# A change to a kernel

A Trainium2 kernel in raw Bass. Each change is traced through the code before it is run; then its result is given, and at the end why.

## The inputs

From the reference program:

~~~python
kernel_name = 'mk_metaformer_d1_conv_nchw256_r2_008c9d'
~~~

The reference program's inputs, by name, type and shape:

~~~text
x: float32 [4, 128, 32, 32]
L0_conv_qkv_cmp_w: float32 [128, 384]
L0_conv_qkv_cmp_b: float32 [384]
L0_conv_qkv_slc_w: float32 [128, 384]
L0_conv_qkv_slc_b: float32 [384]
L0_conv_cmpk_w1: float32 [2048, 256]
L0_conv_cmpk_b1: float32 [256]
L0_conv_cmpk_w2: float32 [256, 128]
L0_conv_cmpk_b2: float32 [128]
L0_conv_cmpv_w1: float32 [2048, 256]
L0_conv_cmpv_b1: float32 [256]
L0_conv_cmpv_w2: float32 [256, 128]
L0_conv_cmpv_b2: float32 [128]
L0_conv_pos_embed: float32 [1, 16, 128]
L0_conv_win_qkv_w: float32 [128, 384]
L0_conv_win_qkv_b: float32 [384]
L0_conv_win_proj_w: float32 [128, 128]
L0_conv_win_proj_b: float32 [128]
L0_conv_win_bias_table: float32 [169, 4]
L0_conv_proj_cmp_w: float32 [128, 128]
L0_conv_proj_cmp_b: float32 [128]
L0_conv_proj_slc_w: float32 [128, 128]
L0_conv_proj_slc_b: float32 [128]
L0_conv_gate_w1: float32 [128, 32]
L0_conv_gate_b1: float32 [32]
L0_conv_gate_w2: float32 [32, 3]
L0_conv_gate_b2: float32 [3]
L0_ffn_Wr: float32 [128, 8]
L0_ffn_br: float32 [8]
L0_ffn_ln_g: float32 [8, 128]
L0_ffn_ln_b: float32 [8, 128]
L0_ffn_W1: float32 [8, 128, 512]
L0_ffn_b1: float32 [8, 512]
L0_ffn_W2: float32 [8, 512, 128]
L0_ffn_b2: float32 [8, 128]
~~~

## The kernel

This version passes the check below. Parts that the changes do not touch are left out, as marked.

~~~python
import concourse.bass as bass
from concourse import mybir
from contextlib import ExitStack
F32 = mybir.dt.float32
U32 = mybir.dt.uint32
ALU = mybir.AluOpType
ACT = mybir.ActivationFunctionType
AX = mybir.AxisListType
B, C, H, W = 4, 128, 32, 32
N = H * W
NT = N // 128
HEADS, HD = 4, 32
SCALE = HD ** -0.5
KS = 4
NPOS = KS * KS
NBH = (H - KS) // 2 + 1
NB = NBH * NBH
M0, M1 = 128, NB - 128
NSEL = 16
NBLK = (H // KS) * (W // KS)
WS = 7
GRID = 5
WTOK = WS * WS
GH = C // 4
SIDE = 2 * WS - 1
NWIN = GRID * GRID
NPAIR = (NWIN + 1) // 2
NGRP = (NPAIR + 1) // 2
E, HF = 8, 512
HC = HF // 128
EPS_C, EPS_T = 1e-6, 1e-5
T_LAG = 2
NRING = T_LAG + 1
PSLOT = 6
O_LAG = 6
PW_LAG, OW_LAG = 2, 3
W_EARLY = 3
SEL_SP = 8
TOP_STEP = 3
SEL_STEP = NGRP-1
WPARTS = [(0, 10), (10, 10), (20, 5)]
ROW = C + 2
CAP = B * N + 128
NTILE = 2 * B * N // 128 + E
AHEAD = 2
NTAB = NTILE + 4
NPAD = NTAB - 2 * B * N // 128
ZROWS = 2 * B * N + (E + NPAD) * 128
O_B1, O_G, O_LB = HF, HF + HC, HF + HC + 1
W1X = HF + HC + 2
WPK = W1X + HC * C
TSTEP = 32
COLS = ["bq_c", "bk_c", "bv_c", "bq_s", "bk_s", "bv_s", "bq_w", "bk_w", "b1k0", "b1k1", "b1v0", "b1v1",
        "b2k", "gate_b1", "gate_b2", "br", "m0", "m1", "j", "j128"]
COL = {n: i for i, n in enumerate(COLS)}
COL_POS = len(COLS)
COL_DEST = COL_POS + NPOS
NCOL = COL_DEST + 2 * NT
ROW_BVW, ROW_B2V, ROW_PROJ, ROW_IOTA, ROW_BASE, ROW_STEP = 0, 128, 256, 640, 648, 656
NROW = ROW_STEP + TSTEP
def psum_plan(attention, tail, head):
    plan, uses, at = {}, [0] * 8, [0]
    def fill(*names, when=True, pair=False):
        if not when:
            return
        if pair and at[0] % 2:
            at[0] += 1
        for name in names:
            bank = at[0] % 8
            plan[name] = (bank, uses[bank])
            uses[bank] += 1
            at[0] += 1
    for s in "cs" if attention else "":
        for t in range(NT + T_LAG):
            if t < NT:
                fill(f"S{s}{t}a", f"S{s}{t}b", pair=True)
            if t >= NT and s == "c":
                fill(f"SW{t - NT}")
            if t == NT and s == "s":
                fill("xt0", "xt1", when=head)
            if t >= T_LAG:
                fill(f"T{s}{t - T_LAG}a", f"T{s}{t - T_LAG}b")
            if t == O_LAG:
                fill(f"O{s}0")
        if s == "c":
            fill("SW2", "qs0", "qs1", "imp", "Oc1")
            for g in range(PW_LAG, NGRP + OW_LAG):
                if W_EARLY <= g < NGRP:
                    fill(f"SW{g}")
                if 0 <= g - PW_LAG < NGRP:
                    fill(*(f"PW{p}" for p in pairs_of(g - PW_LAG)))
                if 0 <= g - OW_LAG < NGRP:
                    fill(f"OW{g - OW_LAG}")
                if g == SEL_STEP:
                    fill("ks", "vs")
            fill("vt")
    fill("xt0", "xt1", when=head and not attention)
    fill("Os1", *(f"pj{t}" for t in range(6)), when=tail)
    fill("xh0", "xh1", when=head)
    fill("pj6", "pj7", when=tail)
    fill("kc0", "kc1", "vc0", "vc1", "qc0", "qc1", "gh0", "gh1", "kw0", "kw1", "kw2", "qw0", "qw1", "qw2",
         "gz0", "gz1", "mk0", "mk1", "gt", when=head)
    fill("tt0", "tt1", when=tail)
    fill("mv0", when=head)
    fill("rl0", "rl1", when=tail)
    fill("vw0", "vw1", when=head)
    fill("rt", when=tail)
    fill(*(f"vw{g}" for g in range(2, NGRP)), "mv1", "k2", "v2", when=head)
    fill("rk", when=tail)
    return plan, uses
class Phase:
    def __init__(self, planned, base, turn=0):
        self.plan, self.uses = planned
        self.base, self.turn = base, turn
    def before(self, bank):
        return self.base[bank] + self.turn * self.uses[bank]
def pairs_of(g):
    return [p for p in (2 * g, 2 * g + 1) if p < NPAIR]
def pair_rows(p):
    return 64 * (len(windows_of(p)) - 1) + WTOK
def group_shape(g):
    return HEADS * len(pairs_of(g)), pair_rows(2 * g)
def windows_of(p):
    return [w for w in (2 * p, 2 * p + 1) if w < NWIN]
def build(nc, x, wqkv_c, wqkv_s, wqkv_w, w1k, w1v, w2k, w2v, gate_w1, gate_w2, projs, wr, fw1, fw2, fb1,
# ... lines 126 to 128 left out
    LINKS_FIRST, LINKS_MIDDLE = 7, 67
    def opening():
        return Phase(first, [0] * 8)
    def middle_one(b):
        return Phase(middle, first[1], b)
    def closing():
        return Phase(last_one, [first[1][k] + (B - 1) * middle[1][k] for k in range(8)])
    with ExitStack() as ctx:
        def sb(name, shape, dt=F32):
            return ctx.enter_context(nc.sbuf_tensor(name, shape, dt))
        def sem(name):
            return ctx.enter_context(nc.semaphore(name))
# ... lines 141 to 152 left out
        before = sb("before", [128, 128])
# ... lines 154 to 159 left out
        def col(name, p0=0, p1=128):
            return cols[p0:p1, COL[name]:COL[name] + 1]
# ... lines 162 to 185 left out
        v_sb = sb("v_sb", [128, 2, C])
# ... lines 187 to 191 left out
        R = sb("R", [128, 6192])
        PT = R[:, 0:2 * HEADS * PSLOT * 128].rearrange("p (a h n) -> p a h n", a=2, h=HEADS)
        pay = sb("pay", [128, 2, NT, ROW])
        at = [0]
        def part(n):
            at[0] += n
            return R[:, at[0] - n:at[0]]
        WIN = 2 * HEADS * WTOK
# ... lines 200 to 206 left out
        vselT = part(NSEL * NPOS)
# ... lines 208 to 242 left out
        Z = sb("Z", [128, NRING, HEADS])
# ... lines 244 to 267 left out
        ps = ctx.enter_context(nc.psum_tensor("ps", [128, 8 * 512], F32))
# ... lines 269 to 283 left out
        kbd_sel_ready, vselT_ready = sem("kbd_sel_ready"), sem("vselT_ready")
# ... lines 285 to 301 left out
        def bank(ph, name):
            k = ph.plan[name][0]
            return ps[:, 512 * k:512 * k + 512]
        def free_for(ph, name):
            k, n = ph.plan[name]
            return bank_read[k], ph.before(k) + n + 1
        def filled(ph, name):
            k, n = ph.plan[name]
            return bank_full[k], ph.before(k) + n + 1
        def copied(ph, name):
            k, n = ph.plan[name]
            return bank_read[k], ph.before(k) + n + 2
        def full_sem(ph, name):
            return bank_full[ph.plan[name][0]]
        def read_sem(ph, name):
            return bank_read[ph.plan[name][0]]
        def window(w):
            r, c = divmod(w, GRID)
            return WS * r, min(WS, H - WS * r), WS * c, min(WS, W - WS * c)
        def keys_to_blocks(eng, ops, ph, i):
            w0, nw = WPARTS[i]
            name = f"kw{i}"
            eng.wait_ge(zeroed, 7)
            eng.wait_ge(*filled(ph, name))
            for h in range(HEADS):
                p0, p1 = HD * h, HD * h + HD
                dst = kbdw[p0:p1, h, w0 * WTOK:(w0 + nw) * WTOK]
                src = bank(ph, name)[p0:p1, 0:nw * WTOK]
                if ops is nc.scalar:
                    last = ops.activation(dst, src, ACT.Identity, bias=col("bk_w", p0, p1))
                else:
                    last = ops.tensor_scalar(dst, src, col("bk_w", p0, p1), None, ALU.add)
            last.then_inc(read_sem(ph, name), 1)
        def hid(r):
            return ps[:, 512 * (2 + r % 2):512 * (2 + r % 2) + 512]
        def turned(r):
            return ps[:, 512 * (r % 2):512 * (r % 2) + C]
        def outputs(r):
            return ps[:, 512 * (4 + r % 2):512 * (4 + r % 2) + C]
# ... lines 341 to 367 left out
            def select_tokens(b):
                sp.wait_ge(xblk_ready, b + 1)
                sp.wait_ge(sel_ready, b + 1)
                sp.nop(nofuse=True)
                for i in range(SEL_SP):
                    idx = sp.value_load(topc[0:1, i:i + 1], min_val=0, max_val=NBLK - 1)
                    sp.dma_start(xg[:, i, :], xblk[:, bass.ds(idx, 1), :].rearrange("p a s -> p (a s)")).then_inc(xg_in, 16)
            def store_t(b):
                sp.wait_ge(t_ready, b + 1)
                sp.dma_start(t_d[bass.ds(b, 1), :, :].rearrange("a p n -> (a p) n") if not isinstance(b, int) else t_d[b, :, :],
                             r_P[:, 0:N]).then_inc(t_stored, 16)
# ... lines 379 to 400 left out
            def load_rows(i, k):
                row = sp.value_load(tab_i[0:1, 1, bass.ds(4 * i + k, 1)],
                                    min_val=0, max_val=E * CAP + (NPAD - 1) * 128)
                sp.dma_start(xrow[:, k, :], xs_d[bass.ds(row, 128), :]).then_inc(xrow_in[k], 16)
# ... lines 405 to 424 left out
        def _(pool):
# ... lines 426 to 438 left out
            def inverse_root(k):
                pool.wait_ge(var_ready, k + 1)
                gp.tensor_tensor(rstd[:, :], vpe[:, :], minus_half[:, :], ALU.pow).then_inc(rstd_ready, 1)
            def head(ph, b, norm):
                inverse_root(norm)
                pool.wait_ge(*copied(ph, "xh0"))
                pool.wait_ge(*copied(ph, "xh1"))
                pool.nop(nofuse=True)
                for wr in range(GRID):
                    nr = min(WS, H - WS * wr)
# ... lines 449 to 459 left out
            def windows(b):
                for g in range(NGRP + 1):
                    if g < NGRP:
                        n, np_ = group_shape(g)
                        pool.wait_ge(wmax_ready, b * NGRP + g + 1)
                        v = tw[g % 3][0:np_, 0:n * WTOK].rearrange("p (a m) -> p a m", m=WTOK)
                        gp.tensor_tensor(v, v, nmw[0:np_, g % 3, 0:n].unsqueeze(2).to_broadcast([np_, n, WTOK]),
                                         ALU.add).then_inc(wsub_ready, 1)
                    if g >= 1:
                        n, np_ = group_shape(g - 1)
                        k = (g - 1) % 3
                        pool.wait_ge(wrz_ready, b * NGRP + g)
                        v = ew[k][0:np_, 0:n * WTOK].rearrange("p (a m) -> p a m", m=WTOK)
                        gp.tensor_tensor(v, v, rZw[0:np_, k, 0:n].unsqueeze(2).to_broadcast([np_, n, WTOK]),
                                         ALU.mult).then_inc(wprob_ready, 1)
                    if g in (4, 5):
                        pool.wait_ge(sel_ready, b + 1)
                        pool.nop(nofuse=True)
                        n = (NSEL - SEL_SP) // 2
                        for i in range(SEL_SP + n * (g - 4), SEL_SP + n * (g - 3)):
                            idx = pool.value_load(topc[0:1, i:i + 1], min_val=0, max_val=NBLK - 1)
                            last = gp.tensor_copy(xg[:, i, :], xblk[:, bass.ds(idx, 1), :].rearrange("p a s -> p (a s)"))
                        last.then_inc(xg_ready, 1)
            def scatter_rows(b):
                for k in range(2):
                    pool.wait_ge(pay2_ready if k else pay_ready, b + 1)
                    pool.nop(nofuse=True)
                    for t in range(NT):
                        gp.indirect_dma_start(xs_d, bass.IndirectOffsetOnAxis(pos[:, NT * k + t:NT * k + t + 1], 0),
                                              pay[:, k, t, :], None).then_inc(scattered, 16)
            head(opening(), 0, 0)
            with pool.Fori(0, B - 1) as b:
# ... lines 492 to 496 left out
                pool.wait_ge(scattered, 16 * 2 * NT * (b + 1))
                pool.nop(nofuse=True)
                gp.memset(token[:, :], 0.0).then_inc(place_free, 1)
            windows(B - 1)
# ... lines 501 to 503 left out
            def weight_and_place(i, n):
                k, turn = n % 4, i + n // 4
                pool.wait_ge(xrow_in[k], 16 * turn + 16)
                if not isinstance(turn, int) or turn > 0:
                    pool.wait_ge(y_out[k], 16 * turn)
                pool.nop(nofuse=True)
                gp.tensor_copy(wd[:, k, :], xrow[:, k, C:C + 2]).then_inc(wd_ready, 1)
            def outputs_out(i):
                for r in range(4):
                    weight_and_place(i, r + 1)
                    pool.wait_ge(wd_ready, 4 * i + r + 1)
                    pool.wait_ge(y_ready, 4 * i + r + 3)
                    pool.nop(nofuse=True)
                    gp.indirect_dma_start(z_d, bass.IndirectOffsetOnAxis(wd[:, r, 1:2].bitcast(U32), 0),
                                          yrow[:, r, :], None).then_inc(y_out[r], 16)
# ... lines 519 to 523 left out
        def _(act):
            sc = nc.scalar
            def hidden_units(ph, name, a):
                h, bias = {"mk": (hk, "b1k"), "mv": (hv, "b1v")}[name]
                act.wait_ge(*filled(ph, f"{name}{a}"))
                sc.activation(h[:, a, :], bank(ph, f"{name}{a}")[:, 0:NB], ACT.Gelu,
                              bias=col(f"{bias}{a}")).then_inc(read_sem(ph, f"{name}{a}"), 1)
            def attention(ph, b):
                def exps(s, base, t, m):
                    act.wait_ge(max_ready, b * 2 * NT + base + t + 1)
                    for h in range(HEADS):
                        name = f"S{s}{t}{'ab'[h // 2]}"
                        last = sc.activation(Pb[t % NRING][:, h, 0:m], bank(ph, name)[:, (h % 2) * m:(h % 2) * m + m], ACT.Exp,
                                             bias=nmx[:, t % NRING, h:h + 1], accum_out=Z[:, t % NRING, h:h + 1])
                        if h % 2:
                            last.then_inc(read_sem(ph, name), 1)
                def second_chunk(s, t, m1):
                    name = f"T{s}{t}b"
                    act.wait_ge(*filled(ph, name))
                    dst = PT[0:m1, 1, :, 128 * (t % PSLOT):128 * (t % PSLOT) + 128]
                    src = bank(ph, name)[0:m1, :].rearrange("p (h n) -> p h n", h=HEADS)
                    if s == "c":
                        sc.activation(dst, src, ACT.Copy, accum_out=impacc[0:m1, 1, t:t + 1]).then_inc(read_sem(ph, name), 1)
                    else:
                        sc.activation(dst, src, ACT.Copy).then_inc(read_sem(ph, name), 1)
                act.wait_ge(t_stored, 16 * b + 16)
                for t in range(NT + T_LAG):
                    if t < NT:
                        exps("c", 0, t, NB)
                    if t >= T_LAG:
                        second_chunk("c", t - T_LAG, M1)
                for g in range(NGRP + OW_LAG):
                    if g < NGRP:
                        n, np_ = group_shape(g)
                        act.wait_ge(wsub_ready, b * NGRP + g + 1)
                        sc.activation(ew[g % 3][0:np_, 0:n * WTOK], tw[g % 3][0:np_, 0:n * WTOK], ACT.Exp)\
                          .then_inc(wexp_ready, 1)
                    if 0 <= g - PW_LAG < NGRP:
                        for p in pairs_of(g - PW_LAG):
                            np_ = pair_rows(p)
                            act.wait_ge(*filled(ph, f"PW{p}"))
                            sc.activation(ptw[0:WTOK, p % 4, :, 0:np_],
                                          bank(ph, f"PW{p}")[0:WTOK, :].rearrange("p (h n) -> p h n", h=HEADS)[:, :, 0:np_],
                                          ACT.Copy).then_inc(read_sem(ph, f"PW{p}"), 1)
                act.wait_ge(*filled(ph, "vt"))
                sc.activation(v_sb[:, :, :].rearrange("p a c -> p (a c)"), bank(ph, "vt")[:, 0:2 * C],
                              ACT.Copy).then_inc(read_sem(ph, "vt"), 1)
                for t in range(NT + T_LAG):
                    if t < NT:
                        exps("s", NT, t, 256)
                    if t >= T_LAG:
                        second_chunk("s", t - T_LAG, 128)
            def seam(ph, t, h):
                if t is not None:
                    sc.activation(x_res, x_tok[:, :, :], ACT.Copy).then_inc(xres_ready, 1)
                    act.wait_ge(xres_ready, t + 1)
                if h is not None:
                    for i in range(2):
                        act.wait_ge(*filled(ph, f"xt{i}"))
                        sc.activation(x_tok[:, 4 * i:4 * i + 4, :].rearrange("p t c -> p (t c)"), bank(ph, f"xt{i}"),
                                      ACT.Copy).then_inc(read_sem(ph, f"xt{i}"), 1)
                    for i in range(2):
                        act.wait_ge(*filled(ph, f"xh{i}"))
                        sc.activation(xhatT[:, 16 * i:16 * i + 16, :].rearrange("p r c -> p (r c)"), bank(ph, f"xh{i}"),
                                      ACT.Copy).then_inc(read_sem(ph, f"xh{i}"), 1)
                    for i in range(2):
                        act.wait_ge(*filled(ph, f"kc{i}"))
                        sc.activation(kcT[:, 16 * i:16 * i + 16, :].rearrange("p r c -> p (r c)"), bank(ph, f"kc{i}"),
                                      ACT.Identity, bias=col("bk_c")).then_inc(read_sem(ph, f"kc{i}"), 1)
                    for i in range(2):
                        act.wait_ge(*filled(ph, f"gh{i}"))
                        sc.activation(gh[:, 512 * i:512 * i + 512], bank(ph, f"gh{i}"), ACT.Gelu,
                                      bias=col("gate_b1")).then_inc(read_sem(ph, f"gh{i}"), 1)
                    keys_to_blocks(act, sc, ph, 1)
                    keys_to_blocks(act, sc, ph, 2)
                    for i in (0, 2):
                        w0, nw = WPARTS[i]
                        act.wait_ge(*filled(ph, f"qw{i}"))
                        sc.activation(qwT[:, w0 * WTOK:(w0 + nw) * WTOK], bank(ph, f"qw{i}")[:, 0:nw * WTOK],
                                      ACT.Identity, bias=col("bq_w")).then_inc(read_sem(ph, f"qw{i}"), 1)
                    for i in range(2):
                        act.wait_ge(*filled(ph, f"gz{i}"))
                        sc.activation(gz[0:3, 512 * i:512 * i + 512], bank(ph, f"gz{i}")[0:3, :], ACT.Identity,
                                      bias=col("gate_b2", 0, 3)).then_inc(read_sem(ph, f"gz{i}"), 1)
                    for a in range(2):
                        hidden_units(ph, "mk", a)
                    act.wait_ge(*filled(ph, "gt"))
                    sc.activation(ge[:, :, :].rearrange("p t g -> p (t g)"), bank(ph, "gt")[:, 0:3 * NT], ACT.Exp,
                                  scale=-1.0).then_inc(read_sem(ph, "gt"), 1)
                if t is not None:
                    for i in range(2):
                        act.wait_ge(*filled(ph, f"tt{i}"))
                        sc.activation(xtT[:, 512 * i:512 * i + 512], bank(ph, f"tt{i}"), ACT.Copy)\
                          .then_inc(read_sem(ph, f"tt{i}"), 1)
                if h is not None:
                    hidden_units(ph, "mv", 0)
                if t is not None:
                    for i in range(2):
                        act.wait_ge(*filled(ph, f"rl{i}"))
                        sc.activation(gr[0:E, 512 * i:512 * i + 512], bank(ph, f"rl{i}")[0:E, :], ACT.Identity,
                                      bias=col("br", 0, E)).then_inc(read_sem(ph, f"rl{i}"), 1)
                if t is not None:
                    act.wait_ge(xn_ready, 2 * t + 2)
                    sc.activation(pay[:, 1, :, 0:C], pay[:, 0, :, 0:C], ACT.Copy).then_inc(pay2_ready, 1)
                    act.wait_ge(ldif_ready, t + 1)
                    sc.activation(ldif[:, 1, :], ldif[:, 0, :], ACT.Exp).then_inc(lexp_ready, 1)
                if h is not None:
                    hidden_units(ph, "mv", 1)
# ... lines 632 to 644 left out
            def expert_weights(i, n):
                e = act.value_load(tab_i[0:1, 0, bass.ds(4 * i + n, 1)], min_val=0, max_val=E - 1)
                sc.activation(wx[:, n % 4, :], fw_sb[:, bass.ds(e, 1), 0:W1X].rearrange("p a n -> p (a n)"), ACT.Copy)\
                  .then_inc(wx_ready, 1)
            def hidden(r, n):
                act.wait_ge(h_full, n)
                for c in range(HC):
                    last = sc.activation(hT[:, r % 2, c, :], hid(r)[:, C * c:C * c + C], ACT.Gelu,
                                         bias=wx[:, r, O_B1 + c:O_B1 + c + 1])
                last.then_inc(h_ready, 1)
# ... lines 655 to 674 left out
        def _(dve):
# ... lines 676 to 684 left out
            def link(ins):
                links[1] += 1
                ins.then_inc(dve_done, 1)
                dve.wait_ge(dve_done, links[0] + links[1])
            def normalise(k, src, dst, eps, ready, started=None):
# ... lines 690 to 700 left out
                for t in range(NT):
                    last = ve.tensor_scalar(dst[:, t, :], src[:, t, :], mv[:, t, 0:1], rstd[:, t:t + 1],
                                            ALU.subtract, ALU.mult)
                    if t % 4 == 3:
                        last.then_inc(ready, 1)
            def queries(ph, name, bias):
                for i in range(2):
                    dve.wait_ge(*filled(ph, f"{name}{i}"))
                    ve.tensor_scalar(qT[:, 512 * i:512 * i + 512], bank(ph, f"{name}{i}"), col(bias), SCALE,
                                     ALU.add, ALU.mult).then_inc(read_sem(ph, f"{name}{i}"), 1)
            def branch_output(ph, s, i, dst):
                dve.wait_ge(*filled(ph, f"O{s}{i}"))
                ve.tensor_copy(dst[:, 512 * i:512 * i + 512], bank(ph, f"O{s}{i}")).then_inc(read_sem(ph, f"O{s}{i}"), 1)
            def attention(ph, b):
                def maxima(s, t, m):
                    dve.wait_ge(*filled(ph, f"S{s}{t}a"))
                    dve.wait_ge(*filled(ph, f"S{s}{t}b"))
                    k = ph.plan[f"S{s}{t}a"][0]
                    v = ps[:, 512 * k:512 * k + 1024].rearrange("p (a n) -> p a n", a=2)[:, :, 0:2 * m]
                    ve.tensor_reduce(nmx[:, t % NRING, :].rearrange("p (a h) -> p a h", a=2),
                                     v.rearrange("p a (h m) -> p a h m", h=2), AX.X, ALU.max, negate=True)\
                      .then_inc(max_ready, 1)
                def divide(s, t, m):
                    dve.wait_ge(*copied(ph, f"S{s}{t}b"))
                    link(ve.reciprocal(rZ[:, t % NRING, :], Z[:, t % NRING, :]))
                    for h in range(HEADS):
                        v = Pb[t % NRING][:, h, 0:m]
                        last = ve.tensor_scalar(v, v, rZ[:, t % NRING, h:h + 1],
                                                None, ALU.mult)
                    last.then_inc(prob_ready, 1)
                def first_chunk(s, t):
                    name = f"T{s}{t}a"
                    dve.wait_ge(*filled(ph, name))
                    dst = PT[:, 0, :, 128 * (t % PSLOT):128 * (t % PSLOT) + 128]
                    src = bank(ph, name).rearrange("p (h n) -> p h n", h=HEADS)
                    if s == "c":
                        ve.tensor_scalar(dst, src, 1.0, None, ALU.mult, ALU.add,
                                         accum_out=impacc[:, 0, t:t + 1]).then_inc(read_sem(ph, name), 1)
                    else:
                        ve.tensor_copy(dst, src).then_inc(read_sem(ph, name), 1)
                def window_scores(g):
                    n, np_ = group_shape(g)
                    k, m = g % 3, n * WTOK
                    dve.wait_ge(*filled(ph, f"SW{g}"))
                    if n > HEADS:
                        ve.scalar_tensor_tensor(
                            out=tw[k][0:np_, 0:m].rearrange("p (a m) -> p a m", a=2),
                            in0=bank(ph, f"SW{g}")[0:np_, 0:m].rearrange("p (a m) -> p a m", a=2), scalar=SCALE,
                            in1=wbias[0:np_, :, :].rearrange("p h m -> p (h m)").unsqueeze(1)
                            .to_broadcast([np_, 2, HEADS * WTOK]),
                            op0=ALU.mult, op1=ALU.add).then_inc(read_sem(ph, f"SW{g}"), 1)
                    else:
                        ve.scalar_tensor_tensor(
                            out=tw[k][0:np_, 0:m], in0=bank(ph, f"SW{g}")[0:np_, 0:m], scalar=SCALE,
                            in1=wbias[0:np_, :, :].rearrange("p h m -> p (h m)"),
                            op0=ALU.mult, op1=ALU.add).then_inc(read_sem(ph, f"SW{g}"), 1)
                    dve.wait_ge(*copied(ph, f"SW{g}"))
                    ve.tensor_reduce(nmw[0:np_, k, 0:n], tw[k][0:np_, 0:m].rearrange("p (a m) -> p a m", m=WTOK),
                                     AX.X, ALU.max, negate=True).then_inc(wmax_ready, 1)
                def window_sums(g):
                    n, np_ = group_shape(g)
                    k = (g) % 3
                    dve.wait_ge(wexp_ready, b * NGRP + g + 1)
                    link(ve.tensor_reduce(Zw[0:np_, k, 0:n],
                                          ew[k][0:np_, 0:n * WTOK].rearrange("p (a m) -> p a m", m=WTOK),
                                          AX.X, ALU.add))
                    ve.reciprocal(rZw[0:np_, k, 0:n], Zw[0:np_, k, 0:n]).then_inc(wrz_ready, 1)
                def tiles(s, m, dst):
                    for t in range(NT + T_LAG):
                        if t < NT:
                            maxima(s, t, m)
                        if 1 <= t <= NT:
                            divide(s, t - 1, m)
                        if t >= T_LAG:
                            first_chunk(s, t - T_LAG)
                        if t >= NT and s == "c":
                            window_scores(t - NT)
                        if t == O_LAG + 1:
                            branch_output(ph, s, 0, dst)
                dve.wait_ge(bias_in, 32)
                tiles("c", NB, ocT)
                dve.wait_ge(*copied(ph, f"Tc{NT - 1}a"))
                dve.wait_ge(*copied(ph, f"Tc{NT - 1}b"))
                ve.tensor_reduce(impcol[:, 0:1], impacc[:, 0, :], AX.X, ALU.add)
                ve.tensor_reduce(impcol[0:M1, 1:2], impacc[0:M1, 1, :], AX.X, ALU.add).then_inc(impcol_ready, 1)
                window_sums(0)
                window_scores(2)
                queries(ph, "qs", "bq_s")
                window_sums(1)
                def top_blocks():
                    dve.wait_ge(*filled(ph, "imp"))
                    ve.tensor_copy(imprun[0:1, 0, :], bank(ph, "imp")[0:1, 0:NB]).then_inc(read_sem(ph, "imp"), 1)
                    dve.wait_ge(*copied(ph, "imp"))
                    dve.nop(nofuse=True)
                    link(ve.max(top[0:1, 0:8], imprun[0:1, 0, :]))
                    dve.nop(nofuse=True)
                    ve.max_index(topi[0:1, 0:8], top[0:1, 0:8], imprun[0:1, 0, :])
                    link(ve.match_replace(imprun[0:1, 1, :], top[0:1, 0:8], imprun[0:1, 0, :], -1.0))
                    dve.nop(nofuse=True)
                    link(ve.max(top[0:1, 8:16], imprun[0:1, 1, :]))
                    dve.nop(nofuse=True)
                    link(ve.max_index(topi[0:1, 8:16], top[0:1, 8:16], imprun[0:1, 1, :]))
                    ve.tensor_scalar(topc[0:1, :], topi[0:1, :], float(NBLK - 1), None, ALU.min).then_inc(sel_ready, 1)
                branch_output(ph, "c", 1, ocT)
                def flip(name, bias):
                    dve.wait_ge(*filled(ph, name))
                    ve.tensor_scalar(kdup[:, :, :, :],
                                     bank(ph, name)[:, 0:NSEL * NPOS].rearrange("p (k s) -> p k s", s=NPOS)
                                     .unsqueeze(2).to_broadcast([128, NSEL, 2, NPOS]),
                                     col(bias), None, ALU.add).then_inc(read_sem(ph, name), 1)
                    dve.wait_ge(*copied(ph, name))
                    link(ve.transpose(kflip[:, :, :, :].rearrange("p k a s -> p (k a s)"),
                                      kdup[:, :, :, :].rearrange("p k a s -> p (k a s)")))
                    link(ve.tensor_scalar(khalf[:, :, :], kflip[:, :, 0, :], col("m0"), None, ALU.mult))
                def selected_keys():
                    flip("ks", "bk_s")
                    for h in range(HEADS):
                        p0, p1 = HD * h, HD * h + HD
                        last = ve.scalar_tensor_tensor(
                            out=kbd[p0:p1, h, :].rearrange("p (k i) -> p k i", i=NPOS), in0=kflip[p0:p1, :, 1, :],
                            scalar=col("m1", p0, p1), in1=khalf[p0:p1, :, :], op0=ALU.mult, op1=ALU.add)
                    last.then_inc(kbd_sel_ready, 1)
                    dve.wait_ge(kbd_sel_ready, b + 1)
                def selected_values():
                    flip("vs", "bv_s")
                    ve.scalar_tensor_tensor(
                        out=vselT[:, :].rearrange("p (k i) -> p k i", i=NPOS), in0=kflip[:, :, 1, :],
                        scalar=col("m1"), in1=khalf[:, :, :], op0=ALU.mult, op1=ALU.add).then_inc(vselT_ready, 1)
                for g in range(PW_LAG, NGRP + OW_LAG):
                    if W_EARLY <= g < NGRP:
                        window_scores(g)
                    if W_EARLY <= g <= NGRP:
                        window_sums(g - 1)
                    if g == TOP_STEP:
                        top_blocks()
                    if 0 <= g - OW_LAG < NGRP:
                        q = g - OW_LAG
                        dve.wait_ge(*filled(ph, f"OW{q}"))
                        for w in range(4 * q, min(4 * q + 4, NWIN)):
                            r0, nr, c0, ncol = window(w)
                            last = ve.tensor_copy(
# ... lines 842 to 844 left out
                        last.then_inc(read_sem(ph, f"OW{q}"), 1)
                    if g == SEL_STEP + 1:
                        selected_keys()
                    if g == SEL_STEP + 2:
                        selected_values()
                tiles("s", 256, osT)
# ... lines 851 to 865 left out
            def values(ph):
                for g in range(NGRP):
                    n = min(4, NWIN - 4 * g)
                    dve.wait_ge(*filled(ph, f"vw{g}"))
                    ve.tensor_tensor(vw[:, 4 * g:4 * g + n, :],
                                     bank(ph, f"vw{g}")[0:WTOK, 0:n * C].rearrange("p (w c) -> p w c", c=C),
                                     rows[0:WTOK, ROW_BVW:ROW_BVW + C].unsqueeze(1).to_broadcast([WTOK, n, C]),
                                     ALU.add).then_inc(read_sem(ph, f"vw{g}"), 1)
            def rows_of_picks(ph):
                dve.wait_ge(*filled(ph, "rk"))
                ve.tensor_tensor(rkb[:, :, :], bank(ph, "rk")[:, 0:NT * E].rearrange("p (t e) -> p t e", e=E),
                                 rows[:, ROW_BASE:ROW_BASE + E].unsqueeze(1).to_broadcast([128, NT, E]),
                                 ALU.add).then_inc(read_sem(ph, "rk"), 1)
                ve.tensor_copy(cum[:, 0, :], cum[:, NT, :])
                dve.wait_ge(*copied(ph, "rk"))
                for i in range(2):
                    last = ve.tensor_tensor(oneh[:, i, :, :], oneh[:, i, :, :], rkb[:, :, :], ALU.mult)
                link(last)
                link(ve.tensor_reduce(posf[:, :, :], oneh[:, :, :, :], AX.X, ALU.add))
                ve.tensor_copy(pos[:, :], posf[:, :, :].rearrange("p k t -> p (k t)")).then_inc(pay_ready, 1)
            def seam(ph, t_, h, norm):
# ... lines 887 to 895 left out
                if h is not None:
# ... lines 897 to 903 left out
                    for i in range(2):
                        dve.wait_ge(*filled(ph, f"vc{i}"))
                        ve.tensor_scalar(vcT[:, 16 * i:16 * i + 16, :].rearrange("p r c -> p (r c)"), bank(ph, f"vc{i}"),
                                         col("bv_c"), None, ALU.add).then_inc(read_sem(ph, f"vc{i}"), 1)
                    queries(ph, "qc", "bq_c")
                    keys_to_blocks(dve, ve, ph, 0)
                    dve.wait_ge(*filled(ph, "qw1"))
                    w0, nw = WPARTS[1]
                    ve.tensor_scalar(qwT[:, w0 * WTOK:(w0 + nw) * WTOK], bank(ph, "qw1")[:, 0:nw * WTOK],
                                     col("bq_w"), None, ALU.add).then_inc(read_sem(ph, "qw1"), 1)
                if t_ is not None:
                    for t in range(4, NT):
                        dve.wait_ge(*copied(ph, f"pj{t}"))
# ... lines 917 to 930 left out
                if t_ is not None:
# ... lines 932 to 934 left out
                    dve.wait_ge(*copied(ph, "rt"))
                    dve.nop(nofuse=True)
                    for t in range(NT):
                        last = ve.max(lmax[:, t, :], lg[:, t, :])
# ... lines 939 to 979 left out
            def step(ins):
                done[0] += 1
                ins.then_inc(table_step, 1)
                dve.wait_ge(table_step, done[0])
# ... lines 984 to 1003 left out
            def expert_input(i, n):
                r = n % 4
                dve.wait_ge(wx_ready, 4 * i + n + 1)
                dve.wait_ge(tr_full, 4 * i + n + 1)
                ve.tensor_scalar(xe[:, r % 2, :], turned(r), wx[:, r, O_G:O_G + 1], wx[:, r, O_LB:O_LB + 1],
                                 ALU.mult, ALU.add).then_inc(xe_ready, 1)
            def tiles4(i):
                for r in range(4):
                    expert_input(i, r + AHEAD)
                    e = dve.value_load(tab_i[0:1, 0, bass.ds(4 * i + r, 1)], min_val=0, max_val=E - 1)
                    dve.wait_ge(y_full, 4 * i + r + 1)
                    ve.tensor_tensor(yb[:, r % 2, :], outputs(r), b2_all[:, bass.ds(e * C, C)], ALU.add).then_inc(yb_ready, 1)
                    dve.wait_ge(wd_ready, 4 * i + r + 1)
                    if not isinstance(i, int):
                        dve.wait_ge(y_out[r], 16 * i)
                    dve.wait_ge(yb_ready, 4 * i + r + 1)
                    ve.tensor_scalar(yrow[:, r, :], yb[:, r % 2, :], wd[:, r, 0:1], None, ALU.mult).then_inc(y_ready, 1)
# ... lines 1021 to 1034 left out
        def _(pe):
            mm, tr = nc.tensor.matmul, nc.tensor.transpose
            def transposes(ph, name, srcs, k, m):
                pe.wait_ge(*free_for(ph, name))
                for j, src in enumerate(srcs):
                    last = tr(bank(ph, name)[0:m, k * j:k * j + k], src, ident[0:k, 0:k])
                last.then_inc(full_sem(ph, name), 1)
            def project(ph, name, weights, rhs, n, m=128):
                pe.wait_ge(*free_for(ph, name))
                dst = bank(ph, name)[0:m, 0:n]
                mm(dst, weights, rhs, start=True, stop=True).then_inc(full_sem(ph, name), 1)
            def pixels(i):
                return xhatT[:, 16 * i:16 * i + 16, :]
            def pixels(i):
                return xhatT[:, 16 * i:16 * i + 16, :]
            def branch_output(ph, s, i, chunks):
                for k in "ab":
                    pe.wait_ge(*copied(ph, f"T{s}{4 * i + 3}{k}"))
                name = f"O{s}{i}"
                pe.wait_ge(*free_for(ph, name))
                for t0, t1 in ((0, 4),) if i == 0 else ((4, PSLOT), (PSLOT, NT)):
                    o, n = 128 * (t0 % PSLOT), 128 * (t1 - t0)
                    for a, m in enumerate(chunks):
                        for h in range(HEADS):
                            last = mm(bank(ph, name)[HD * h:HD * h + HD, 128 * (t0 - 4 * i):128 * (t1 - 4 * i)],
                                      v_sb[0:m, a, HD * h:HD * h + HD], PT[0:m, a, h, o:o + n],
                                      start=(a == 0), stop=(a == 1))
                last.then_inc(full_sem(ph, name), 1)
            def window_scores(ph, g):
                pe.wait_ge(*free_for(ph, f"SW{g}"))
                for i, p in enumerate(pairs_of(g)):
                    for j, w in enumerate(windows_of(p)):
                        last = mm(bank(ph, f"SW{g}")[64 * j:64 * j + WTOK, HEADS * WTOK * i:HEADS * WTOK * (i + 1)],
                                  qwT[:, WTOK * w:WTOK * w + WTOK], kbdw[:, :, WTOK * w:WTOK * w + WTOK],
                                  start=True, stop=True)
                last.then_inc(full_sem(ph, f"SW{g}"), 1)
            def image_by_tokens(ph, h):
                pe.wait_ge(x_in, h * 16 + 16)
                for i in range(2):
                    transposes(ph, f"xt{i}", [x_sb[:, 512 * i + 128 * j:512 * i + 128 * j + 128] for j in range(4)], 128, 128)
            def window_values(ph, gs):
                for g in gs:
                    pe.wait_ge(*free_for(ph, f"vw{g}"))
                    for w in range(4 * g, min(4 * g + 4, NWIN)):
                        last = mm(bank(ph, f"vw{g}")[0:WTOK, C * (w % 4):C * (w % 4) + C], xwin[:, w, :],
                                  qkvw_sb[:, 2 * C:3 * C], start=True, stop=True)
                    last.then_inc(full_sem(ph, f"vw{g}"), 1)
            def value_layer(ph, a):
                pe.wait_ge(*free_for(ph, f"mv{a}"))
                for s in range(NPOS):
                    r, c = divmod(s, KS)
                    last = mm(bank(ph, f"mv{a}")[:, 0:NB],
                              w1v_sb[:, s, C * a:C * a + C], vcT[:, r:r + 2 * NBH - 1:2, c:c + 2 * NBH - 1:2],
                              start=(s == 0), stop=(s == NPOS - 1))
                last.then_inc(full_sem(ph, f"mv{a}"), 1)
            def branches_by_tokens(ph, ts):
                for t in ts:
                    name = f"pj{t}"
                    pe.wait_ge(*free_for(ph, name))
                    for i, src in enumerate((ocT[:, 128 * t:128 * t + 128], osT[:, 128 * t:128 * t + 128],
                                             owT[:, 128 * t:128 * t + 128])):
                        last = mm(bank(ph, name)[:, C * i:C * i + C], src, proj_sb[:, i, :], start=True, stop=True)
                    last.then_inc(full_sem(ph, name), 1)
            def attention(ph, b, following):
                def tiles(s, base, chunks):
                    mk = sum(chunks)
                    for t in range(NT + T_LAG):
                        if t < NT:
                            for k in range(2):
                                name = f"S{s}{t}{'ab'[k]}"
                                pe.wait_ge(*free_for(ph, name))
                                mm(bank(ph, name)[:, 0:2 * mk], qT[:, 128 * t:128 * t + 128],
                                   kbd[:, 2 * k:2 * k + 2, 0:mk], start=True, stop=True).then_inc(full_sem(ph, name), 1)
                        if t >= NT and s == "c":
                            window_scores(ph, t - NT)
                        if t == NT and s == "s" and following is not None:
                            image_by_tokens(ph, following)
                        q = t - T_LAG
                        if q >= 0:
                            pe.wait_ge(prob_ready, b * 2 * NT + base + q + 1)
                            for a, m in enumerate(chunks):
                                name = f"T{s}{q}{'ab'[a]}"
                                transposes(ph, name, [Pb[q % NRING][:, h, M0 * a:M0 * a + m] for h in range(HEADS)], 128, m)
                        if t == O_LAG:
                            branch_output(ph, s, 0, chunks)
                tiles("c", 0, (M0, M1))
                window_scores(ph, 2)
                pe.wait_ge(tail_in, 64)
                for i in range(2):
                    project(ph, f"qs{i}", qkvs_sb[:, 0:C], pixels(i), 512)
                pe.wait_ge(impcol_ready, b + 1)
                pe.wait_ge(*free_for(ph, "imp"))
                mm(bank(ph, "imp")[0:1, 0:M0], impcol[:, 0:1], ident[:, :], start=True, stop=True)
                mm(bank(ph, "imp")[0:1, M0:NB], impcol[0:M1, 1:2], ident[0:M1, 0:M1], start=True, stop=True)\
                    .then_inc(full_sem(ph, "imp"), 1)
                branch_output(ph, "c", 1, (M0, M1))
                for g in range(PW_LAG, NGRP + OW_LAG):
                    if W_EARLY <= g < NGRP:
                        window_scores(ph, g)
                    if 0 <= g - PW_LAG < NGRP:
                        q = g - PW_LAG
                        pe.wait_ge(wprob_ready, b * NGRP + q + 1)
                        for i, p in enumerate(pairs_of(q)):
                            np_ = pair_rows(p)
                            pe.wait_ge(*free_for(ph, f"PW{p}"))
                            pe.nop(nofuse=True)
                            for h in range(HEADS):
                                o = (HEADS * i + h) * WTOK
                                last = tr(bank(ph, f"PW{p}")[0:WTOK, 128 * h:128 * h + np_],
                                          ew[q % 3][0:np_, o:o + WTOK], ident[0:np_, 0:np_])
                            last.then_inc(full_sem(ph, f"PW{p}"), 1)
                    if 0 <= g - OW_LAG < NGRP:
                        q = g - OW_LAG
                        pe.wait_ge(*free_for(ph, f"OW{q}"))
                        for i, p in enumerate(pairs_of(q)):
                            pe.wait_ge(*copied(ph, f"PW{p}"))
                            pe.nop(nofuse=True)
                            for j, w in enumerate(windows_of(p)):
                                for h in range(HEADS):
# ... lines 1154 to 1156 left out
                        last.then_inc(full_sem(ph, f"OW{q}"), 1)
                    if g == SEL_STEP:
                        pe.wait_ge(xg_in, 16 * SEL_SP * (b + 1))
                        pe.wait_ge(xg_ready, 2 * b + 2)
                        for name, k in (("ks", 1), ("vs", 2)):
                            project(ph, name, qkvs_sb[:, C * k:C * k + C],
                                    xg[:, :, :].rearrange("p k s -> p (k s)"), NSEL * NPOS)
                pe.wait_ge(vselT_ready, b + 1)
                transposes(ph, "vt", [vselT[:, 128 * a:128 * a + 128] for a in range(2)], 128, 128)
                for i in range(2):
                    pe.wait_ge(*copied(ph, f"qs{i}"))
                pe.nop(nofuse=True)
                pe.wait_ge(kbd_sel_ready, b + 1)
                pe.wait_ge(*copied(ph, "vt"))
                tiles("s", NT, (128, 128))
            def seam(ph, t_, h):
                if h is not None and t_ is None:
                    image_by_tokens(ph, h)
                if t_ is not None:
                    branch_output(ph, "s", 1, (128, 128))
                    pe.wait_ge(*copied(ph, "Oc1"))
                    pe.wait_ge(*copied(ph, "Os1"))
                    pe.wait_ge(*copied(ph, f"OW{NGRP - 1}"))
                    branches_by_tokens(ph, range(6))
                if h is not None:
# ... lines 1182 to 1289 left out
            def turn_rows(r, loaded):
                pe.wait_ge(xrow_in[r], loaded)
                tr(turned(r), xrow[:, r, 0:C], ident[:, :]).then_inc(tr_full, 1)
            def first_layer(r, n):
                pe.wait_ge(xe_ready, n)
                for c in range(HC):
                    last = mm(hid(r)[:, C * c:C * c + C], wx[:, r, C * c:C * c + C], xe[:, r % 2, :], start=True, stop=True)
                last.then_inc(h_full, 1)
# ... lines 1298 to 1322 left out
def kernel(**inputs):
# ... lines 1324 to 1328 left out
    def put(name, v):
        v = v.reshape(-1)
        cols[:v.size, COL[name]] = v
    L = C // NPOS
# ... lines 1333 to 1385 left out
    aps = {k: nc.dram_tensor(k, v.shape, F32, kind="ExternalInput").ap() for k, v in arrays.items()}
    out = nc.dram_tensor("out", (B, C, N), F32, kind="ExternalOutput").ap()
    for name, shape in (("xs_d", (E * CAP + NPAD * 128, ROW)), ("z_d", (ZROWS, C)), ("t_d", (B, 128, N))):
        aps[name] = nc.dram_tensor(name, shape, F32, kind="Internal").ap()
# ... lines 1390 to 1393 left out
~~~

## The check

Each version is built for the chip and then run in the instruction-level simulator with its race detector on. The run must end, and the outputs must be finite and agree with the reference within bounds. A version can fail by a data race, a semaphore race, a deadlock, NaN or inf, wrong values, a read of memory that it has not written, or a refusal by the build. The simulator fills memory that was never written with NaN and refuses most reads of bytes that still belong to an earlier tile.

## Change 1, to the kernel above

~~~diff
--- before.py
+++ after.py
@@ -36,7 +36,7 @@
 PW_LAG, OW_LAG = 2, 3
 W_EARLY = 3
 SEL_SP = 8
-TOP_STEP = 3
+TOP_STEP = 4
 SEL_STEP = NGRP-1
 WPARTS = [(0, 10), (10, 10), (20, 5)]
 ROW = C + 2
~~~

### Trace

1. The diff has one hunk. `TOP_STEP` goes from 3 to 4. Its only printed use is `if g == TOP_STEP: top_blocks()` in the Vector engine's `attention`. The move concerns the read of PSUM tile `imp`, the increment of its `bank_read`, the buffers `imprun`, `top`, `topi`, `topc`, and `sel_ready`. `psum_plan` and the PE code do not use the name.

2. Constants: NWIN = 25, NPAIR = 13, NGRP = 7, SEL_STEP = 6. The loop `for g in range(PW_LAG, NGRP + OW_LAG)` runs g = 2 to 9. Before the change the Vector order is: g=3: `window_scores(3)`, `window_sums(2)`, `top_blocks()`, OW0 copies; g=4: `window_scores(4)`, and so on. After it, g=3 has no `top_blocks`, and g=4 is `window_scores(4)`, `window_sums(3)`, `top_blocks()`, OW1 copies.

3. Which banks are involved? `fill` gives banks round robin, `bank = at[0] % 8`. For the middle plan, branch "c":
 - t=0: S 0,1; t=1: 2,3; t=2: S 4,5 and T 6,7; t=3: 8 to 11; t=4: 12 to 15; t=5: 16 to 19.
 - t=6: S 20,21, T 22,23, Oc0 24; t=7: the pair rule skips 25, S 26,27, T 28,29.
 - t=8: SW0 30, T 31,32; t=9: SW1 33, T 34,35.
 - Then SW2 36, qs0 37, qs1 38, imp 39, Oc1 40.
 - g=2: PW0 41, PW1 42. g=3: SW3 43, PW2 44, PW3 45, OW0 46. g=4: SW4 47.
 So imp is position 39, bank 7, and SW4 is position 47, bank 7 again. Nothing between them takes bank 7.

4. Counts on bank 7: the uses at 7, 15, 23, 31 are n = 0 to 3, imp is n = 4, SW4 is n = 5. `free_for(SW4)` is `ph.before(k) + n + 1` = before + 6. `copied(imp)` is before + 4 + 2 = before + 6. The two are the same value of the same semaphore, so SW4 is free exactly when imp has been read. The remaining constant 1 is the same in both formulas and cancels.

5. Who supplies that increment? Only `ve.tensor_copy(imprun[0:1, 0, :], bank(ph, "imp")...).then_inc(read_sem(ph, "imp"), 1)`, the first copy in `top_blocks`. Each earlier tile of bank 7 has its own increment, already counted in n. No later tile of bank 7 can give one before SW4 is filled.

6. Does PE reach SW4 before that read? At g=3 PE fills SW3 (43, bank 3, after T at 35, which is read), PW2 and PW3 and OW0 (46, bank 6, after qs1 at 38, read by `queries`). None needs imp read. At g=4 its first line is `window_scores(ph, g)`, which begins `pe.wait_ge(*free_for(ph, f"SW{g}"))`: it needs before + 6 on bank 7 and stands at before + 5.

7. Does the Vector engine reach `top_blocks` without SW4? At g=3 it does `window_scores(3)`, `window_sums(2)` and the OW0 copies, all of which can be met. At g=4, `W_EARLY <= 4 < 7`, so `window_scores(4)` runs first with `dve.wait_ge(*filled(ph, f"SW{g}"))`. PE increments that full semaphore only after its matmuls into SW4, which stand behind the wait of step 6. `top_blocks()` comes after this wait in the Vector stream. The Trainium skill's architecture overview says that each engine has its own instruction stream and meets the others only through semaphores, so the later copy cannot pass the blocked wait.

8. Could the old order show the same cycle? With TOP_STEP 3 the imp copy stands in g=3, before `window_scores(4)`. PE filled imp before its loop, so the copy runs and bank 7 becomes free. The cycle is therefore new with this change.

9. Other places: `sel_ready` is awaited by SP's `select_tokens` and by Pool at g = 4 and 5 in `windows`. Pool's wait comes after its work for group 4 and the multiply for group 3, so it adds further waiters but no earlier failure. `imprun` and `topc` are never touched before the stall, so no race comes first. The left-out lines of the Vector engine's `attention` are the OW copy operands, which do not bear on the cycle.

10. Forecast: in the first image PE waits on bank 7 for imp's read, while the Vector engine waits for SW4 ahead of that read. The cycle does not depend on timing and holds on every schedule. No fault is found that would be met before it, so the run should stall.

Verdict before the run: it deadlocks (chance of passing: 2 in 100).

### Result

The version deadlocked.

~~~text
DeadlockException: Deadlock detected!
simulate(): machine quiescent with 25 timeline(s) still parked — deadlock:
  Core 0: PE waits for ACT, ACT waits for PL, PL waits for DVE, DVE waits for PE.
  The program has branches, so an instruction said to be still to come may never run.
  Core 0: PE is stuck at I-4548 (Matmult, kernel.py:1067): bank_read7 (Sem115) is 9 and must be >= 10. ACT I-1546 (Activation, kernel.py:546) adds 1 on each pass of its loop, and ACT is stuck in that loop at I-1643; 31 more inst
~~~

## Why change 1 failed

Another version passed the same check. Against the failing version (the hunks that bear on the fault; 10 others are left out):

~~~diff
--- before.py
+++ after.py
@@ -34,10 +34,9 @@
 PSLOT = 6
 O_LAG = 6
 PW_LAG, OW_LAG = 2, 3
-W_EARLY = 3
+W_EARLY = 2
 SEL_SP = 8
-TOP_STEP = 4
-SEL_STEP = NGRP-1
+SEL_STEP = NGRP-2
 WPARTS = [(0, 10), (10, 10), (20, 5)]
 ROW = C + 2
 CAP = B * N + 128
@@ -78,14 +77,16 @@
                 fill(f"SW{t - NT}")
             if t == NT and s == "s":
                 fill("xt0", "xt1", when=head)
+            if t == T_LAG and s == "s":
+                fill("vt")
             if t >= T_LAG:
                 fill(f"T{s}{t - T_LAG}a", f"T{s}{t - T_LAG}b")
             if t == O_LAG:
                 fill(f"O{s}0")
         if s == "c":
-            fill("SW2", "qs0", "qs1", "imp", "Oc1")
-            for g in range(PW_LAG, NGRP + OW_LAG):
-                if W_EARLY <= g < NGRP:
+            fill("qs0", "qs1", "imp", "Oc1")
+            for g in range(W_EARLY, NGRP + OW_LAG):
+                if g < NGRP:
                     fill(f"SW{g}")
                 if 0 <= g - PW_LAG < NGRP:
                     fill(*(f"PW{p}" for p in pairs_of(g - PW_LAG)))
@@ -801,6 +799,7 @@
                     dve.nop(nofuse=True)
                     link(ve.max_index(topi[0:1, 8:16], top[0:1, 8:16], imprun[0:1, 1, :]))
                     ve.tensor_scalar(topc[0:1, :], topi[0:1, :], float(NBLK - 1), None, ALU.min).then_inc(sel_ready, 1)
+                top_blocks()
                 branch_output(ph, "c", 1, ocT)
                 def flip(name, bias):
                     dve.wait_ge(*filled(ph, name))
@@ -826,13 +825,11 @@
                     ve.scalar_tensor_tensor(
                         out=vselT[:, :].rearrange("p (k i) -> p k i", i=NPOS), in0=kflip[:, :, 1, :],
                         scalar=col("m1"), in1=khalf[:, :, :], op0=ALU.mult, op1=ALU.add).then_inc(vselT_ready, 1)
-                for g in range(PW_LAG, NGRP + OW_LAG):
-                    if W_EARLY <= g < NGRP:
+                for g in range(W_EARLY, NGRP + OW_LAG):
+                    if g < NGRP:
                         window_scores(g)
-                    if W_EARLY <= g <= NGRP:
+                    if g <= NGRP:
                         window_sums(g - 1)
-                    if g == TOP_STEP:
-                        top_blocks()
                     if 0 <= g - OW_LAG < NGRP:
                         q = g - OW_LAG
                         dve.wait_ge(*filled(ph, f"OW{q}"))
~~~

The rule is in the code: `free_for` and `copied` both count reads of a bank. In the attention plan `imp` is position 39 and `SW4` position 47, both bank 7, with n = 4 and n = 5. The message gives 9 present and 10 needed. That fits the first image with a base of 4: 4 + 5 + 1 = 10. The tenth increment is the `ve.tensor_copy(imprun[0:1, 0, :], ...)` that opens `top_blocks()`.

With `TOP_STEP = 4` that call stands behind `window_scores(4)`, whose `dve.wait_ge(*filled(ph, f"SW{g}"))` needs PE's matmuls. PE waits on bank 7 before issuing them. Pool then lacks `wmax_ready` and ACT lacks `wsub_ready` for group 4. The message draws PE waiting for ACT because an ACT loop also increments bank 7. The increment actually missing is the Vector engine's.

The repair calls `top_blocks()` before the window loop and drops `TOP_STEP`. This cures the cycle: `imp` is read before the loop, so before any wait for a window tile of the loop. The plan change, which takes `SW2` out of the tiles ahead of the loop, also moves `imp` to position 38, bank 6, next used by `OW0` at 46. That move and the other retimings are not needed for the cure.

A chip would likely hang too (not run): the waits are real, and the Trainium skill's page on debugging hangs lists an unsatisfiable set of semaphore waits as a usual cause.

The trace in hindsight. The forecast was right, and by the real cause. Steps 4, 6 and 7 decided it: equal thresholds, PE's wait, and the Vector wait ahead of the read. Their before + 5 and before + 6 recount to the 9 and 10 printed.

Step 9 is false on Pool: "so it adds further waiters". Pool never reaches its `sel_ready` wait. At g = 4 it first needs `wmax_ready` at 0 * 7 + 4 + 1 = 5, while the Vector engine has given 4, for groups 0 to 3.

The result settles that the stall falls in the first image and that no race is reported before it. No deciding step rested on left-out lines; the base of 4 was not needed, because it cancels.

To carry over. When a PSUM read is moved later in one engine's stream, find the next tile on the same bank, and check that the reader does not wait for that tile to be filled before doing the moved read.
